# Conditioned transformer block: modulated norms, causal attention, gated projection and MLP

A Trainium2 kernel in Tile, and a series of changes to it. Each change is traced through the code, then its result is given.

The kernel works on 16 blocks of 512 tokens (eight batches, two halves each), with D = 512 and 16 heads of 32. For each block it normalizes and modulates rows, projects queries, keys and values, attends causally, projects out under a gate, and runs a gated MLP onto the residual rows. TensorE accumulates in three `l` banks for linear work and in separate PSUM tiles for scores and weighted sums, while most linear steps use a seven-product Strassen form whose last two products run in a side generator `tail`. Python generators emit the linear steps of `plan[w]` beside the attention of block w, and a cost model with `written`, `left` and `NEVER` chooses the emission order. The framework derives slots and semaphore waits from that emission order.

## The inputs

The reference program's inputs, by name, type and shape:

~~~text
x: float32 [8, 1024, 512]
cond_1024: float32 [8, 512]
L0_cond_Wqkv: float32 [512, 1536]
L0_cond_Wproj: float32 [512, 512]
L0_cond_bproj: float32 [512]
L0_cond_W1: float32 [512, 2048]
L0_cond_b1: float32 [2048]
L0_cond_W2: float32 [2048, 512]
L0_cond_b2: float32 [512]
L0_cond_g1: float32 [512]
L0_cond_be1: float32 [512]
L0_cond_g2: float32 [512]
L0_cond_be2: float32 [512]
L0_cond_Wada: float32 [512, 3072]
L0_cond_bada: float32 [3072]
~~~

## The kernel

This version passes the check below. Parts that the changes do not touch are left out, as marked.

~~~python
from contextlib import ExitStack
import concourse.bass as bass
import concourse.tile as tile
from concourse import mybir
from concourse.bass import ts
from concourse.masks import make_causal_mask, make_identity
from concourse._compat import with_exitstack
F32 = mybir.dt.float32
BF16 = mybir.dt.bfloat16
AF = mybir.ActivationFunctionType
ALU = mybir.AluOpType
AX = mybir.AxisListType
PSUM = bass.MemoryType.PSUM
H = 16
EPS = 1e-5
MASKED = -1e30
@with_exitstack
def kernel_body(
    ctx: ExitStack,
    tc: tile.TileContext,
    x: bass.AP,
    cond: bass.AP,
# ... lines 23 to 36 left out
):
    nc = tc.nc
    B, T, D = x.shape
    HD = W1.shape[1]
    P = 128
    hd = D // H
    scale = float(hd) ** -0.5
    TB = 512
    NTT = TB // P
    NHALF = T // TB
    NC = D // P
    NF = HD // P
    HPG = P // hd
    NMOD = 6 * NC
    NQ = HD // D
    HB = D // 2
    RING = 9
    const = ctx.enter_context(tc.tile_pool(name="const", bufs=1))
    wp = ctx.enter_context(tc.tile_pool(name="wp", bufs=RING))
    kvp = ctx.enter_context(tc.tile_pool(name="kvp", bufs=3))
    act = ctx.enter_context(tc.tile_pool(name="act", bufs=2))
    xrp = ctx.enter_context(tc.tile_pool(name="xrp", bufs=1))
    pp = ctx.enter_context(tc.tile_pool(name="pp", bufs=1))
    rowp = ctx.enter_context(tc.tile_pool(name="rowp", bufs=1))
    tmp = ctx.enter_context(tc.tile_pool(name="tmp", bufs=2))
    small = ctx.enter_context(tc.tile_pool(name="small", bufs=2))
    kept = ctx.enter_context(tc.tile_pool(name="kept", bufs=1, space=bass.MemoryType.DRAM))
    ps_st = ctx.enter_context(tc.tile_pool(name="ps_st", bufs=1, space=PSUM))
    ps_po = ctx.enter_context(tc.tile_pool(name="ps_po", bufs=1, space=PSUM))
    ps_l = ctx.enter_context(tc.tile_pool(name="ps_l", bufs=1, space=PSUM))
    ctx.enter_context(tc.manual_schedule())
    blocks = [(b, h) for b in range(B) for h in range(NHALF)]
    NB = len(blocks)
# ... lines 70 to 73 left out
    NEVER = float("inf")
    SYNC, PIPE, SWITCH, TABLE = 100, 250, 150, 1283
    COLUMN = 0.84
    table = [None]
    spent = [0.0]
    def due(reads=(), writes=()):
        t = 0.0
        for k in reads:
            t = max(t, written.get(k, 0.0))
        for k in writes:
            t = max(t, left.get(k, 0.0))
        return t
    def note(engine, ns, reads=(), writes=(), port=False):
        start = max(now[engine], due(reads, writes))
        if port:
            start = max([start] + [b for a, b in pool_spans if a <= start < b])
        end = start + ns
        now[engine] = end
        if engine == "POOL":
            pool_spans.append((start, end))
            del pool_spans[:-16]
        for k in reads:
            left[k] = max(left.get(k, 0.0), end + SYNC)
        for k in writes:
            written[k] = end + SYNC
        return end
    def note_pe(ns, form, reads=(), writes=()):
        now["PE"] = max(now["PE"], due(reads, writes))
        if shape[0] != form:
            shape[0] = form
            now["PE"] += SWITCH
        note("PE", ns, reads)
        spent[0] += ns
        for k in writes:
            written[k] = now["PE"] + PIPE
    def note_act(ns, func, reads=(), writes=()):
        if func is not None and table[0] != func:
            table[0] = func
            ns += TABLE
        note("ACT", ns, reads, writes)
    def exp_table():
        if table[0] != "exp":
            nc.scalar.preload_act_table_set("natural_log_exp_and_others")
    def sooner(reads, writes, dve, act):
        t = due(reads, writes)
        return "DVE" if max(now["DVE"], t) + dve <= max(now["ACT"], t) + act else "ACT"
# ... lines 120 to 132 left out
    banks = [ps_l.tile([P, TB], F32, tag=f"l{i}", name=f"bank_{i}") for i in range(3)]
    live = [False] * len(banks)
    BANK = "a bank"
    def bank_at():
        free = [left.get(("l", i), 0.0) for i in range(3) if not live[i]]
        return min(free, default=NEVER)
    def lin_bank():
# ... lines 140 to 144 left out
        return i
    def copy_out(dst, bank, src, writes=(), last=True):
        key = ("l", bank)
        if sooner([key], writes, 690, 585) == "DVE":
            nc.vector.tensor_copy(dst, src)
            note("DVE", 690, [key], writes)
        else:
            nc.scalar.copy(dst, src)
            note_act(585, None, [key], writes)
        live[bank] = not last
    def combine_out(out, bank, src, other, reads=(), writes=(), op=ALU.add, last=True):
        nc.vector.tensor_tensor(out, src, other, op)
        note("DVE", 690, [("l", bank), *reads], writes)
        live[bank] = not last
    def matmul(ps, lhsT, rhs, start, stop, reads=(), bank=None):
        if len(rhs.shape) == 3:
            ps = ps.rearrange("p (a n) -> p a n", a=rhs.shape[1])
        for j in range(HPG):
            r = slice(j * hd, (j + 1) * hd)
            columns = lhsT[:, j, :] if len(lhsT.shape) == 3 else lhsT[:, r]
            nc.tensor.matmul(
                ps[r], columns, rhs, start=start, stop=stop, skip_group_check=True
            )
        n = 1
        for d in rhs.shape[1:]:
            n *= d
        note_pe(2 * COLUMN * n, "columns", reads, [] if bank is None else [("l", bank)])
    SQ = 32
    def token_tile(columns, i, n):
        if is_turned(f"m{n}"):
            return columns.rearrange("p (a t r) -> p t a r", t=2, r=SQ)[:, i]
        return columns[:, ts(i, P)]
    def row_tiles_of(rows, n):
        if is_turned(f"m{n}"):
            tiles = rows.rearrange("(h a t r) d -> h t a r d", h=2, t=2, r=SQ)
            return [tiles[i // 2, i % 2] for i in range(NTT)]
        return [rows[ts(i, P), :] for i in range(NTT)]
    MM = 853
    TR = 108
    def rows_of(w, i, k):
        r0 = (i * NC + k) * P
        return w[r0 : r0 + P, :]
    def quarter(w, i, kh, fh):
        r0, f0 = kh * HB, i * D + fh * HB
        if w is W2:
            r0, f0 = kh * (HD // 2) + i * HB, fh * HB
        return w[r0 : r0 + HB, f0 : f0 + HB].rearrange("(k p) n -> p k n", p=P)
    def mlp_steps(n):
        return [("u", n, i) for i in range(NQ)] + [("d", n, part) for part in range(4)]
    plan = {
        -1: [("mod", 1), ("turn",), ("mod", 0), ("sums", "k", 0), ("at", 0)]
        + [("load_xa", 1), ("sums", "q", 0), ("k", 0), ("norm_a", 1), ("q", 0), ("columns",)]
        + [("sums", "v", 0), ("at", 1), ("v", 0)],
        0: [("load_xa", 2), ("preps",), ("k", 1), ("norm_a", 2), ("gates", "a"), ("q", 1)]
        + [("mod", 4), ("at", 2), ("v", 1), ("mod", 3), ("gates", "m")],
    }
    late, downs = [], []
    for w in range(1, NB):
        n = w - 1
        m = mlp_steps(n)
        even = blocks[n][1] == 0
        rows_a = [("rows", blocks[n][0], "a")] if even else []
        rows_m = [("rows", blocks[n][0], "m")] if even else []
        at = [("at", w + 2)] if w + 2 < NB else []
        ups = m[:1] + ([("load_xa", w + 2)] if w + 2 < NB else []) + m[1:3]
        ups += ([("norm_a", w + 2)] if w + 2 < NB else []) + m[3:4] + at
        head = rows_a + [("load_xr", n)]
        if w == 1:
            steps = head + [("k", w + 1), ("proj", n), ("mt", n), ("q", w + 1)]
        elif w == 2:
            steps = downs[2:] + [("v", w)] + head + [("proj", n), ("mt", n), ("q", w + 1), ("k", w + 1)]
        elif w < NB - 1:
            steps = late + head + [("v", w), ("proj", n), ("mt", n)] + downs + [("q", w + 1), ("k", w + 1)]
        else:
            steps = late + head + [("v", w), ("proj", n), ("mt", n)] + downs
        cut = m[2] if blocks[w][1] == 0 else None
        i = ups.index(cut) if cut in ups else len(ups)
        plan[w] = steps + rows_m + ups[:i]
        late, downs = ups[i:], m[4:]
        if w == 1:
            plan[w] += downs[:2]
        if w == NB - 1:
            plan[w] += late + downs[:2]
            downs = downs[2:]
    n = NB - 1
    plan[NB] = [("load_xr", n), downs[0], ("beside", ("proj", n)), downs[1], ("mt", n)] + mlp_steps(n)
    plain_proj = (NB - 2, NB - 1)
    kept_sums = {}
    column_source = {"k": (Wqkv, 1), "q": (Wqkv, 0), "v": (Wqkv, 2)}
# ... lines 234 to 240 left out
    ORDER = ("A11", "A12", "S2", "S1", "S3", "S4", "A22")
    DOWN_ORDER = (("A11", "S1"), ("S4", "A12"), ("S2",), ("S3", "A22"))
    AT = {"A11": (0, 0), "A12": (1, 0), "A22": (1, 1)}
    FULL = {"A11": (0, 0), "A12": (1, 0), "A21": (0, 1), "A22": (1, 1)}
    RAW = ((0, 0), (1, 0), (0, 1), (1, 1))
    GATES = {"a": (2, bproj), "m": (5, None)}
    def raw_step(step):
        return step[0] in ("k", "q", "v") and step[1] == 0
# ... lines 249 to 280 left out
    def planned_time(w):
        parts = sum(8 * MM * len(DOWN_ORDER[step[2]]) for step in plan[w] if step[0] == "d")
        return parts + sum(costs.get(step[0], 0) for step in plan[w])
    ring, used, taken = [], set(), [0]
    queue_free = [0.0]
    def fetch(upto=NEVER):
        while len(ring) < min(len(order), upto) and (len(ring) < RING or len(ring) - RING in used):
# ... lines 288 to 292 left out
            w = wp.tile([P, D], F32, tag="w", name=f"w_{i}")
# ... lines 294 to 301 left out
    def take(count):
        i = taken[0]
        taken[0] += count
        return list(range(i, taken[0]))
    def piece(i):
        fetch()
        assert len(ring) > i
        return ring[i]
    def release(*indices):
        used.update(indices)
        fetch()
    def halves(i):
        return piece(i).rearrange("p (k n) -> p k n", n=HB)
    cond_sb = tmp.tile([P, TB], F32, tag="y", name="cond_sb")[:B, :]
    nc.sync.dma_start(cond_sb, cond)
    def is_turned(key):
        n = int(key[1:])
        return n >= 4 if key[0] == "a" else 4 <= n < NB - 1
    def row_tile(name):
        return tmp.tile([P, NTT, D], F32, tag="hat", name=name, bufs=1)
    def load_x(n):
        b, h = blocks[n]
        rows = row_tile(f"hat_{n}")
        if is_turned(f"a{n}"):
            for a in range(P // SQ):
                r0 = h * TB + a * P
                nc.sync.dma_start(
                    rows[a * SQ : (a + 1) * SQ, :, :],
                    x[b, r0 : r0 + P, :].rearrange("(t r) d -> r t d", r=SQ),
                )
        else:
            for t in range(NTT):
                nc.sync.dma_start(rows[:, t, :], x[b, h * TB + t * P : h * TB + (t + 1) * P, :])
        return [rows[:, t, :] for t in range(NTT)]
    x_pre = {0: load_x(0)}
    ada = {}
    for i in (1, 0):
        ada[i] = act.tile([P, NC, TB], F32, tag="hT", name=f"ada_{i}", bufs=NQ)
# ... lines 340 to 344 left out
    cond_act = tmp.tile([P, TB], F32, tag="top", name="cond_act", bufs=1)[:B, :]
# ... lines 346 to 350 left out
    for some in row_sets:
        count = sum(n for _, n in some)
        rows = tmp.tile([P, TB], F32, tag="y", name=f"rows_{first_row}")[:count, :P]
# ... lines 354 to 363 left out
    ident = const.tile([P, P], F32, tag="ident", name="ident")
    make_identity(nc, ident)
    condT = const.tile([P, NC, hd], F32, tag="condT", name="condT")
    nc.gpsimd.memset(condT, 0.0)
    eps = const.tile([P, 1], F32, tag="eps", name="eps")
    nc.gpsimd.memset(eps, EPS)
    mask = const.tile([P, 2 * P], F32, tag="mask", name="mask")
    for i in range(2):
        make_causal_mask(nc, mask[:, ts(i, P)], MASKED)
    ones = const.tile([P, P], F32, tag="ones", name="ones")
    nc.gpsimd.memset(ones, 1.0)
    minus_ones = const.tile([P, P], BF16, tag="minus_ones", name="minus_ones")
    nc.gpsimd.memset(minus_ones, -1.0)
    mcols = const.tile([P, NTT, P], BF16, tag="mcols", name="mcols")
# ... lines 378 to 382 left out
    cols = const.tile([P, first_row], F32, tag="cols", name="cols")
# ... lines 384 to 392 left out
    NORMS = {1: ("a", O_G1, O_BE1, 0), 4: ("m", O_G2, O_BE2, 3)}
    def modulation(i):
# ... lines 395 to 414 left out
        flat = small.tile([P, P], F32, tag="flat", name=f"flat_{i}", bufs=1)
# ... lines 416 to 423 left out
        if i in NORMS:
            name, o_g, o_b, shift_at = NORMS[i]
            gain = const.tile([P, NC, B], F32, tag=f"gain{name}", name=f"gain{name}")
            shift = const.tile([P, NC, B], F32, tag=f"shift{name}", name=f"shift{name}")
            grown = small.tile([P, NC, B], F32, tag="grown", name=f"grown_{name}")
# ... lines 429 to 434 left out
        else:
            gain, shift = columns_of["a" if i == 0 else "m"]
            combine_out(shift, bank, pm, shift)
    def half(i, size):
        return slice(i * size, (i + 1) * size)
    def spread(o):
        return cols[:, o : o + NC].unsqueeze(2).to_broadcast([P, NC, B])
    gate_rows = {}
    kept_rows = {}
    def gates(kind):
# ... lines 445 to 447 left out
        b_gate = tmp.tile([P, D], F32, tag="y", name=f"b_gate_{kind}")[:B, :]
        nc.sync.dma_start(b_gate, bada[i * D : (i + 1) * D].unsqueeze(0).to_broadcast([B, D]))
        if bias is not None:
            b_out = tmp.tile([P, D], F32, tag="y", name=f"b_out_{kind}")[:B, :]
# ... lines 452 to 471 left out
        for name, row in made:
            kept_rows[name] = kept.tile([B, D], F32, tag=f"kept_{name}", name=f"kept_{name}")
            nc.sync.dma_start(kept_rows[name], row)
    def gate_broadcasts(b, kind):
        for name in [name for name in (f"g{kind}", f"gb{kind}") if name in kept_rows]:
            row = rowp.tile([P, D], F32, tag=f"row{name}", name=f"row_{name}_{b}")
            nc.sync.dma_start(row, kept_rows[name][b : b + 1, :].to_broadcast([P, D]))
            gate_rows[name] = row
    jobs = []
    def add_job(job, reads, first=False):
        at = sum(1 for other in jobs if other[2]) if first else len(jobs)
        jobs.insert(at, (job, reads, first))
    def run_jobs(everything=False):
        while jobs and (
            everything or (now["DVE"] <= now["PE"] and due(jobs[0][1]) <= now["PE"])
        ):
            jobs.pop(0)[0]()
    transfers = []
    def run_transfers(everything=False):
        while transfers:
            i = min(range(len(transfers)), key=lambda i: transfers[i][0])
            if not everything and max(queue_free[0], transfers[i][0]) > now["PE"]:
                return
            ready, transfer = transfers.pop(i)
            queue_free[0] = max(queue_free[0], now["PE"], ready) + 700
            transfer()
    pool_jobs = []
    def run_pool_jobs(everything=False):
        while pool_jobs and (
            everything or (now["POOL"] <= now["PE"] and due(pool_jobs[0][1]) <= now["PE"])
        ):
            pool_jobs.pop(0)[0]()
    excursions = []
    alone = [True]
    def excursion(job, reads, first=False):
        if alone[0]:
            job()
        else:
            excursions.insert(0 if first else len(excursions), (job, reads))
    def run_excursions(limit=None):
        n = len(excursions) if limit is None else min(limit, len(excursions))
        for _ in range(n):
            excursions.pop(0)[0]()
    def hurry():
        while jobs and due(jobs[0][1]) <= now["PE"] + 500:
            jobs.pop(0)[0]()
        while excursions and due(excursions[0][1]) <= now["PE"] + 500:
            excursions.pop(0)[0]()
    hats, last_rows = {}, []
    def normalize(tiles, key, sources):
        for t in range(NTT):
            written["hat", key, t] = NEVER
        mv = small.tile([P, NTT, 2], F32, tag="mv", name=f"mv_{key}")
        rstd = small.tile([P, NTT], F32, tag="rstd", name=f"rstd_{key}")
        offset = small.tile([P, NTT], F32, tag="offset", name=f"offset_{key}")
        got = []
        def statistics(t):
            st = small.tile([P, nc.vector.BN_STATS_DIM], F32, tag="st", name=f"st_{key}_{t}")
# ... lines 530 to 560 left out
    def normalize_tile(xt, key, t, source):
        mv = small.tile([P, 2], F32, tag="mv1", name=f"mv_{key}_{t}")
        rstd = small.tile([P, 1], F32, tag="rstd1", name=f"rstd_{key}_{t}")
        offset = small.tile([P, 1], F32, tag="offset1", name=f"offset_{key}_{t}")
        st = small.tile([P, nc.vector.BN_STATS_DIM], F32, tag="st", name=f"st_{key}_{t}")
# ... lines 566 to 584 left out
    def turn_first():
        st = ps_st.tile([P, HPG, TB], F32, tag="st", name="st_turned")
        for t in range(NTT):
            yield [("hat", "a0", t)], []
            for c in range(NC):
                nc.tensor.transpose(st[:, c, ts(t, P)], hats["a0"][t][:, ts(c, P)], ident)
                note_pe(TR, "whole", [("hat", "a0", t)], ["st"])
        first_turned.append(st)
    def turn_rows(key, tiles, xm):
        squares = xm.rearrange("p c (j r) -> p (c j) r", r=P)
        there = kept.tile([D, TB], F32, tag=f"turned_{key[0]}{int(key[1:]) % 2}", name=f"turned_{key}")
        def turn(t):
            nc.vector.transpose(
                squares[:, :, ts(t, SQ)], tiles[t].rearrange("p (k r) -> p k r", r=SQ)
            )
            note("DVE", 700, [("hat", key, t)], [])
            if t == NTT - 1:
                ready = now["DVE"] + SYNC
                for a in range(P // SQ):
                    transfers.append((ready, lambda a=a: put(a)))
                transfers.append((ready + 5000, get))
        def put(a):
            nc.sync.dma_start(
                there[:, ts(a, P)].rearrange("(k r) n -> r k n", r=SQ),
                squares[a * SQ : (a + 1) * SQ, :, :],
            )
        def get():
            nc.sync.dma_start(xm, there.rearrange("(c p) n -> p c n", p=P))
            written["spread", key] = queue_free[0] + 5000
        written["spread", key] = NEVER
        for t in range(NTT):
            add_job(lambda t=t: turn(t), [("hat", key, t)])
    def modulated(key, gain, shift, b, guards):
# ... lines 618 to 622 left out
        xm = act.tile([P, NC, TB], F32, tag="xm", name=f"xm_{key}")
        sums = act.tile([P, 3, 2, HB], F32, tag="t", name=f"t_{key}")
        one, two = slice(0, 2), slice(2, 4)
        left_half, right_half = slice(0, HB), slice(HB, TB)
        part = {
            "B11": xm[:, one, left_half],
            "B21": xm[:, two, left_half],
            "B22": xm[:, two, right_half],
            "T1": xm[:, one, right_half],
            "T2": sums[:, 0, :, :],
            "T3": sums[:, 1, :, :],
            "T4": sums[:, 2, :, :],
        }
        if rows_turned and key[0] == "m":
            tokens = xm.rearrange("p c (a h n) -> p c h a n", h=2, n=2 * SQ)
            part["B11"], part["T1"] = tokens[:, one, 0], tokens[:, one, 1]
            part["B21"], part["B22"] = tokens[:, two, 0], tokens[:, two, 1]
            for i, t in enumerate(("T2", "T3", "T4")):
                part[t] = sums[:, i, :, :].rearrange("p c (a n) -> p c a n", n=2 * SQ)
        xm_of[key] = part
        at = {t: (key, t) for t in part}
        turned = first_turned.pop() if key == "a0" else None
        if rows_turned:
            turn_rows(key, got, xm)
            yield [("spread", key)], []
        for c in range(NC):
# ... lines 649 to 692 left out
    def accumulate(pairs, reads=(), close=True):
        yield reads, [BANK]
        bank = lin_bank()
        for i, (lhsT, rhs) in enumerate(pairs):
            if i:
                yield [], []
            matmul(banks[bank], lhsT, rhs, i == 0, close and i == len(pairs) - 1, reads, bank)
        return bank
    qTs, kTs, vs = {}, {}, {}
    projected, keyed, valued = set(), set(), set()
    xm_of, hTs, hidden = {}, {}, set()
    SUMS = (("S1", "A21", "A22", ALU.add), ("S2", "S1", "A11", ALU.subtract),
            ("S3", "A11", "A21", ALU.subtract), ("S4", "A12", "S2", ALU.subtract))
    LABEL = {id(Wqkv): "qkv", id(W1): "up", id(W2): "down", id(Wproj): "proj"}
    def keep(w, i, a, piece):
        at = kept.tile([P, D], F32, tag=f"kept_{LABEL[id(w)]}_{i}_{a}", name=f"kept_{LABEL[id(w)]}_{i}_{a}")
        kept_sums[id(w), i, a] = at
        nc.sync.dma_start(at, piece)
    def weight_sums(step, part):
        w, i = source_of(step)
        stage = act.tile([P, NC, TB], F32, tag="hT", name=f"sums_{step[0]}_{i}", bufs=NQ)
# ... lines 714 to 721 left out
    IN_PLACE = (("A22", "A21", "A22", ALU.add, "S1"), ("A21", "A11", "A21", ALU.subtract, "S3"),
                ("A11", "A22", "A11", ALU.subtract, "S2"), ("A12", "A12", "A11", ALU.subtract, "S4"))
    def preparation():
        todo = [(Wproj, 0)] + [(w, i) for w in (W1, W2) for i in range(NQ)]
        loaded = []
        def load(w, i):
            stage = act.tile([P, NC, TB], F32, tag="hT", name=f"prep_{LABEL[id(w)]}_{i}", bufs=NQ)
# ... lines 729 to 746 left out
    prepared = [None]
    def run_preparation(everything=False):
        while prepared[0] is not None:
            if not everything and (
# ... lines 751 to 759 left out
    def sum_weights(step):
        at = take(4)
        part = {kf: halves(j) for kf, j in zip(RAW, at)}
        w = weight_sums(step, part)
        w.update({a: part[kf] for a, kf in AT.items()})
        summed[step] = at, w
    tail_key = [None]
    def strassen(step, x, dest, target, row, done, put=None, after={}):
# ... lines 768 to 776 left out
        def product(a, t, bank=None):
            start = bank is None
            reads = [(x, t)] + ([("sums", *step, a)] if raw and a[0] == "S" else [])
            for i in range(2):
                for k in range(2):
# ... lines 782 to 786 left out
                    else:
                        yield reads, [("l", bank)]
                    if a in at_of and a not in w:
                        w[a] = halves(at_of[a])
                    first, second = w[a][:, k, :], xm_of[x][t][:, k, :]
                    if x[0] == "p":
                        lhsT, rhs = token_tile(second, i, int(x[1:])), first
                    else:
                        lhsT, rhs = (second, first) if row else (first, second)
                        lhsT = lhsT[:, ts(i, P)]
                    matmul(
                        banks[bank][:, ts(i, HB)], lhsT, rhs,
                        start and i + k == 0, k == 1, reads, bank,
                    )
            if a in at_of:
# ... lines 802 to 805 left out
        def blocks_of(bank):
            return banks[bank].rearrange("p (i n) -> p i n", n=HB)
# ... lines 808 to 814 left out
        def partial(kind):
            return tmp.tile([P, 2, HB], F32, tag=kind, name=f"{kind}_{name}", bufs=1)
# ... lines 817 to 839 left out
        def tail():
            yield from product("S4", "B22", c)
            place(0, 1, c, u2, [k2])
            yield from product("A22", "T4", d)
            place(1, 0, d, u2, [k2])
            if raw:
                release(*at)
            written[key] = 0.0
            done()
        written[key] = NEVER
        tail_key[0] = key
        start(tail())
    def key_tag(n):
        return "odd_kT" if n % 2 else f"even_kT_{n // 2 % 2}"
    def project_T(step, store, pool, tag, done):
        n = step[1]
        if tag == "kT":
            dst = pool.tile([P, NC, TB], F32, tag=key_tag(n), name=f"{tag}_{n}", bufs=1)
        else:
            dst = pool.tile([P, NC, TB], F32, tag=tag, name=f"{tag}_{n}")
        store[n] = dst
        yield from strassen(
            step,
            f"a{n}",
            lambda f, t: dst[:, half(f, 2), half(t, HB)],
            (tag, n),
            False,
            done,
        )
    def project_v(step):
        n = step[1]
        yield [("free for v", n)], []
        def valued_now():
            valued.add(n)
            written["v done", n] = 0.0
        v = kvp.tile([P, NTT, D], F32, tag="v", name=f"v_{n}", bufs=2)
# ... lines 876 to 885 left out
    y_count, y_keys = [0], {}
    def y_key(kind, new=False):
        if kind not in y_keys or new:
            y_keys[kind] = ("y", y_count[0] % 2)
            y_count[0] += 1
        return y_keys[kind]
    LANDING = 10000
    def add_to(xt, other, reads, writes, op=ALU.add):
        either(xt, xt, other, op, [*reads, *writes], writes)
    def half_sums(n, t):
# ... lines 896 to 910 left out
        if t == "T2":
            part[t] = tmp.tile([P, 2, HB], F32, tag="t2", name=f"t2_{n}", bufs=1)
# ... lines 913 to 916 left out
    def project_half(n):
# ... lines 918 to 926 left out
        def put(f, t, bank, ps, other, reads, last):
            c = half(f, HB)
            y = tmp.tile([P, 2, HB], F32, tag="y", name=f"y_{n}_{f}_{t}", bufs=2)
# ... lines 930 to 937 left out
        def done():
            run_pool_jobs(True)
            normalize([residual[n][:, t, :] for t in range(NTT)], f"m{n}", [("xr", n, t) for t in range(NTT)])
            written["normal", n] = 0.0
        after = {"B11": lambda: half_sums(n, "T3"), "B21": lambda: half_sums(n, "T4")}
        yield from strassen(("proj", n), f"p{n}", None, None, True, done, put, after)
    def project_out(n):
        at = take(NC)
        yield [("attended", n)], []
        attT = qTs[n]
        tiles = [residual[n][:, t, :] for t in range(NTT)]
        for t, xt in enumerate(tiles):
            xt_job = lambda t=t, xt=xt: add_to(xt, gate_rows["gba"], [("row", "gba")], [("xr", n, t)])
            pool_jobs.append((xt_job, [("xr", n, t)]))
        last = n == NB - 1
        begun = []
        def tokens(c, t):
            return token_tile(attT[:, c, half(t // 2, HB)], t % 2, n)
        def begin(t):
            bank = yield from accumulate(
                [(tokens(c, t), piece(at[c])) for c in range(NC - 1)], [("att", n)], False
            )
            begun.append(bank)
        for t, xt in enumerate(tiles):
            if last:
                while len(begun) <= max(t, 1):
                    yield from begin(len(begun))
                bank = begun[t]
                yield [("att", n, t)], []
                matmul(
                    banks[bank], tokens(NC - 1, t), piece(at[NC - 1]), False, True,
                    [("att", n, t)], bank,
                )
            else:
                bank = yield from accumulate(
                    [(tokens(c, t), piece(at[c])) for c in range(NC)], [("att", n)]
                )
            y = tmp.tile([P, D], F32, tag="y", name=f"y_{n}_{t}", bufs=2)
            ky = y_key("proj", True)
            combine_out(y, bank, banks[bank], gate_rows["ga"], [("row", "ga")], [ky], ALU.mult)
            if last:
                run_pool_jobs(True)
# ... lines 980 to 993 left out
    def up(step):
# ... lines 995 to 1003 left out
        def finished():
            if q == NQ - 1:
                written["m used", n] = 0.0
            excursion(gelu, [("h", n, q)], first=True)
# ... lines 1008 to 1010 left out
        hT = act.tile([P, NC, TB], F32, tag="hT", name=f"hT_{n}_{q}", bufs=NQ)
# ... lines 1012 to 1021 left out
    def settle(n, f, t, y, ky):
        c = half(f, HB)
        gate = gate_rows["gm"][:, c].unsqueeze(1).to_broadcast([P, 2, HB])
        keys = [("xr", n, 2 * t), ("xr", n, 2 * t + 1)]
        add_to(y, gate, [("row", "gm")], [ky], ALU.mult)
        add_to(residual[n][:, half(t, 2), c], y, [ky], keys)
    def store(n, t):
        b, h = blocks[n]
        rows = row_tiles_of(out[b, h * TB : (h + 1) * TB, :], n)
        for i in (2 * t, 2 * t + 1):
            nc.sync.dma_start(rows[i], residual[n][:, i, :])
        stored[n + 1] = max(stored.get(n + 1, 0.0), due([("xr", n, 2 * t), ("xr", n, 2 * t + 1)]))
    def down(n, part):
        left_half, right_half = slice(0, HB), slice(HB, TB)
        at = iter(take(NQ * len(DOWN_ORDER[part])))
        places = {
            "B11": (0, left_half), "B12": (0, right_half),
            "B21": (1, left_half), "B22": (1, right_half),
        }
# ... lines 1041 to 1048 left out
        def product(operand):
# ... lines 1050 to 1052 left out
            for i in range(NQ):
                p = next(at)
                for k in range(2):
                    c = 2 * i + k
                    hT = hTs[n, 2 * kh + c // NC][:, c % NC, tokens]
                    for m in range(2):
# ... lines 1059 to 1061 left out
                        else:
                            yield [], []
                        matmul(
                            banks[bank][:, ts(m, HB)], token_tile(hT, m, n), halves(p)[:, k, :],
                            c + m == 0, c == 2 * NQ - 1, reads, bank,
                        )
                release(p)
            return bank, banks[bank].rearrange("p (i n) -> p i n", n=HB)
        def last_product(u3, next_pieces):
            kh, tokens = places["B21"]
            c = half(1, HB)
            gate = gate_rows["gm"][:, c]
# ... lines 1074 to 1079 left out
            for m in range(2):
# ... lines 1081 to 1092 left out
                y = tmp.tile([P, HB], F32, tag="y", name=f"y_last_{m}")
# ... lines 1094 to 1100 left out
        def stage(kind, tag, bufs=1):
            return tmp.tile([P, 2, HB], F32, tag=tag, name=f"{kind}_d_{n}", bufs=bufs)
        def key(kind):
            return {"u1": "p1", "u3": "p1", "u5": "u4", "u2": "u2"}.get(kind) or y_key(kind)
# ... lines 1105 to 1155 left out
    def perform(step):
# ... lines 1157 to 1163 left out
        elif kind == "gates":
            yield from gates(step[1])
        elif kind == "load_xa":
            x_pre[step[1]] = load_x(step[1])
            written["x", f"a{step[1]}"] = now["PE"] + 6000
        elif kind == "load_xr":
            n = step[1]
            b, h = blocks[n]
            if n % 2:
                yield [("free for xr", n)], []
                spare = key_tag(min(n + 3, NB))
                xr = kvp.tile([P, NTT, D], F32, tag=spare, name=f"xr_{n}", bufs=1)
            else:
                xr = xrp.tile([P, NTT, D], F32, tag="xr", name=f"xr_{n}")
            residual[n] = xr
            for t, rows in enumerate(row_tiles_of(x[b, h * TB : (h + 1) * TB, :], n)):
                nc.sync.dma_start(xr[:, t, :], rows)
                landed = max(now["PE"], stored.get(n - 1, 0.0)) + LANDING + 700 * t
                written["xr", n, t] = landed
        elif kind == "norm_a":
            key = f"a{step[1]}"
            normalize(x_pre.pop(step[1]), key, [("x", key)] * NTT)
        elif kind == "at":
            n = step[1]
            guards = [("m used", n - 3)] if n > 2 else [("v done", 0)] if n == 2 else []
# ... lines 1189 to 1191 left out
        elif kind == "sums":
            sum_weights(step[1:])
        elif kind == "mt":
            n = step[1]
            guards = [("v done", n + 1)]
            start(modulated(f"m{n}", *columns_of["m"], blocks[n][0], guards))
        elif kind == "k":
            yield [("free for k", step[1])], []
            yield from project_T(step, kTs, kvp, "kT", lambda: keyed.add(step[1]))
        elif kind == "q":
            yield from project_T(step, qTs, act, "qT", lambda: projected.add(step[1]))
        elif kind == "v":
            yield from project_v(step)
        elif kind == "preps":
            prepared[0] = [preparation(), 0.0]
            written["prepared up"] = written["prepared"] = NEVER
# ... lines 1208 to 1217 left out
    def linear(windows):
        for w in windows:
            for step in plan[w]:
                yield from perform(step)
# ... lines 1222 to 1230 left out
    def start(it):
        thread = [it, None]
        sides.append(thread)
        advance(thread)
# ... lines 1235 to 1240 left out
    def threads():
        return sides + ([main] if main[0] is not None else [])
    def linear_wait():
        return min((wait_of(thread[1]) for thread in threads()), default=NEVER)
    def work():
        if linear_wait() == NEVER:
            run_jobs(True)
            run_excursions()
            run_transfers(True)
        if linear_wait() == NEVER:
            run_preparation(True)
        assert linear_wait() < NEVER
        before = spent[0]
        advance(min(threads(), key=lambda thread: wait_of(thread[1])))
        done_linear[0] += spent[0] - before
        run_jobs()
# ... lines 1257 to 1259 left out
    def drain():
        while threads():
            work()
    done_linear = [0.0]
    def open_main(windows, rate):
        main[0] = linear(windows)
        stream["due"] = done_linear[0] = 0.0
        stream["rate"] = rate
        advance(main)
    def until(condition):
        while not condition():
            work()
    def step_aside(reads, writes):
        while threads():
            if linear_wait() == NEVER:
                hurry()
            own, other = wait_of((reads, writes)), linear_wait()
            if done_linear[0] < stream["due"]:
                if other > own + 100:
# ... lines 1279 to 1288 left out
    TRIANGLE = [[0], [1, 3], [2]]
# ... lines 1290 to 1305 left out
    def weight_units(n, g):
        h = blocks[n][1]
        whole = [[(k, 0, TB, g)] for k in range(h * NTT)]
        for tri in TRIANGLE:
            parts, at = [], 0
            for i in tri:
                parts.append((h * NTT + i, at, TB - i * P, g))
                at += TB - i * P
            if tri == [2]:
                if g % 2:
                    continue
                parts.append((parts[0][0], at, TB - 2 * P, g + 1))
            whole.append(parts)
        return whole
# ... lines 1320 to 1328 left out
    def keys_of(n, kh):
        return kTs[n - blocks[n][1] + kh]
    def diagonals(parts, sc):
        if parts[-1][4] == parts[0][4]:
            first, span = parts[0][3] - P, len(parts) * P
            return span, sc[:, :, first : first + span]
        return 2 * P, sc.rearrange("p j (a c) -> p j a c", c=2 * P)[:, :, :, P:]
    def scores(n, g, parts):
        h = blocks[n][1]
        for gg in {part[4]: None for part in parts}:
            if (n, gg) not in maxima:
                maxima[n, gg] = small.tile([P, 2, NTT, HPG], F32, tag="mx", name=f"mx_{n}_{gg}")
        reads = [("qT", n), ("kT", n - h + parts[0][1])]
        if (
            linear_wait() > 3000
            and not any(live)
            and wait_of((reads, ["st"])) > wait_of((reads, [BANK])) + 1000
        ):
            scores_by_heads(n, g, parts, reads)
        else:
            scores_at_once(n, g, parts, reads)
        if units[unit_at[0] + 1 :] == [] or units[unit_at[0] + 1][:2] != (n, g):
            split_maxima(n, g, h)
# ... lines 1352 to 1383 left out
    def scores_at_once(n, g, parts, reads):
        h = blocks[n][1]
        step_aside(reads, ["st"])
        sc = ps_st.tile([P, HPG, TB], F32, tag="st", name=f"sc_{n}_{g}_{parts[0][0]}_{parts[0][1]}")
# ... lines 1388 to 1411 left out
    def split_maxima(n, g, h):
# ... lines 1413 to 1416 left out
        rest = small.tile([P, NTT, HPG], F32, tag="rest", name=f"rest_{n}_{g}")
# ... lines 1418 to 1433 left out
    def maxima_rows():
        while rows_due:
# ... lines 1436 to 1446 left out
            row = tmp.tile([P, TB], BF16, tag="mrow", name=f"mrow_{n}_{g}")
# ... lines 1448 to 1454 left out
    def weights_T(n, g, parts):
# ... lines 1456 to 1459 left out
        st = ps_st.tile([P, HPG, TB], F32, tag="st", name=f"st_{n}_{g}_{parts[0][0]}")
# ... lines 1461 to 1486 left out
        pT = pp.tile([P, HPG, TB], F32, tag=f"p{slot}", name=f"pT_{n}_{g}_{parts[0][0]}")
# ... lines 1488 to 1505 left out
    def weigh(n, g, parts, pT, slot, last):
# ... lines 1507 to 1509 left out
        if parts[0][0] == 0:
            outs[n, g] = ps_po.tile([P, TB], F32, tag="o", name=f"po_{n}_{g}")
# ... lines 1512 to 1525 left out
    def finish(n, g):
        run_jobs(True)
        acc, slot = totals.pop((n, g))
        more = unadded if (n, g) == first_end else []
        step_aside([("acc", n, g), *(("p", slot) for *_, slot in more)], [BANK])
        bank = lin_bank()
        terms = [(0, TB, acc, slot)] + [(c0, w, pT, slot) for parts, pT, slot in more for _, c0, w, _ in parts]
        for i, (c0, w, term, held) in enumerate(terms):
            for j in range(HPG):
                r = slice(j * hd, (j + 1) * hd)
                nc.tensor.matmul(
                    banks[bank][r, TB - w :], ones[:, :hd], term[:, j, c0 : c0 + w],
                    start=i == 0, stop=i == len(terms) - 1, skip_group_check=True,
                )
            note_pe(2 * COLUMN * w, "columns", [("acc", n, g), ("p", held)], [("l", bank)])
        free_p.extend([slot, *(held for *_, held in more)])
        top = tmp.tile([P, TB], F32, tag="top", name=f"top_{n}_{g}", bufs=1)
        rec = tmp.tile([P, TB], F32, tag="rec", name=f"rec_{n}_{g}", bufs=1)
        kr = "rec"
        exp_table()
        nc.scalar.activation(rec, banks[bank], AF.Ln)
        note_act(585, "exp", [("l", bank)], [kr])
        live[bank] = False
        nc.scalar.copy(top, outs.pop((n, g)))
        note_act(585, None, ["po"], ["top"])
        def invert(some=slice(0, TB)):
            exp_table()
            nc.scalar.activation(rec[:, some], rec[:, some], AF.Exp, scale=-1.0)
            note_act(170 + 0.84 * (some.stop - some.start), "exp", [kr], [kr])
        if (n, g) == groups[-1]:
            for i in range(NTT):
                some = slice(i * P, (i + 1) * P)
                invert(some)
                nc.vector.tensor_tensor(qTs[n][:, g, some], top[:, some], rec[:, some], ALU.mult)
                note("DVE", 200, [kr, "top"], [("att", n, i)])
            return
        if (n, g) == first_end:
            invert()
            nc.vector.tensor_tensor(qTs[n][:, g, :], top, rec, ALU.mult)
            note("DVE", 700, [kr, "top"], [("att", n)], port=True)
            written["attended", n] = 0.0
            return
        if g == 2 and n not in plain_proj:
            half_sums(n, "T1")
        invert()
        if n == NB - 1 and g == NC - 2:
            nc.vector.tensor_tensor(qTs[n][:, g, :], top, rec, ALU.mult)
            note("DVE", 700, [kr, "top"], [("att", n)], port=True)
        else:
            either(qTs[n][:, g, :], top, rec, ALU.mult, [kr, "top"], [("att", n)])
        if g == NC - 1:
            written["attended", n] = 0.0
# ... lines 1578 to 1593 left out
    def attend():
        previous = None
        for n in range(NB):
# ... lines 1597 to 1599 left out
            for g in range(NC):
# ... lines 1601 to 1603 left out
                for k in range(n_slots):
                    upto = len(units)
                    if nxt < len(groups):
# ... lines 1607 to 1610 left out
                        if k == n_slots - 1 and nxt + 1 < len(groups):
                            upto += max(1, len(score_units(*groups[nxt + 1])) // n_slots)
                    slots.append((g, k, n_slots, upto))
            mine += sum(score_need(*unit) for unit in units[unit_at[0] : slots[-1][3]])
            stream["rate"] = planned_time(n) / mine * (0.7 if n == 0 else 1.0)
            written["free for k", n + 2 if n % 2 else n + 1] = 0.0
            written["free for k", n + 1] = 0.0
            written["free for xr", n - 1] = 0.0
            for g, k, n_slots, upto in slots:
                if (n, g) == groups[-1]:
                    margin[0] = -2000
                parts = weight_units(n, g)[k]
                while rows_due and any((n, part[3]) not in m_rows for part in parts):
                    maxima_rows()
                pT, slot = weights_T(n, g, parts)
# ... lines 1626 to 1664 left out
        if last:
            finish(n, g)
    def next_scores():
        until(lambda: units[unit_at[0]][0] in projected & keyed)
        scores(*units[unit_at[0]])
        unit_at[0] += 1
    def pace(ns):
        stream["due"] += ns * stream["rate"]
    def exp_need(parts):
        used = parts[-1][1] + parts[-1][2]
        return 600 + 900 * used / TB
    def score_need(n, g, parts):
        ns = 300 + sum(100 + 2100 * w / TB for _, _, _, w, _ in parts)
        return ns + (150 + 550 * len(parts) if parts[0][1] == blocks[n][1] else 0)
    needs = sum(exp_need(parts) for n in range(NB) for g in range(NC) for parts in weight_units(n, g))
    needs += sum(score_need(*unit) for unit in units)
    for n in range(NB):
        written["free for xr", n] = 0.0 if n == NB - 1 else NEVER
        written["attended", n] = NEVER
        written["v done", n] = NEVER
        written["m used", n] = NEVER
        if n > 1:
            written["free for v", n] = NEVER
        if n > 2:
            written["free for k", n] = NEVER
    for t in range(NTT):
        written["att", NB - 1, t] = NEVER
    ident_b = const.tile([P, P], BF16, tag="ident_b", name="ident_b")
# ... lines 1693 to 1696 left out
    b2_rows = const.tile([P, 2, HB], F32, tag="b2_rows", name="b2_rows")
# ... lines 1698 to 1716 left out
_INS = [
# ... lines 1718 to 1733 left out
_OUTS = [((8, 1024, 512), "float32")]
def kernel(**inputs):
# ... lines 1736 to 1742 left out
    for name in _INS:
        a = _np.ascontiguousarray(inputs[name])
        arrays[f"in_{name}_dram"] = a
        args.append(
            nc.dram_tensor(
# ... lines 1748 to 1750 left out
    for i, (shape, dtype) in enumerate(_OUTS):
        dt = _mybir.dt.from_np(_np.dtype(dtype))
        args.append(nc.dram_tensor(f"out_{i}_dram", shape, dt, kind="ExternalOutput").ap())
# ... lines 1754 to 1759 left out
~~~

## The check

Each version is built for the chip and then run in the instruction-level simulator with its race detector on. The run must end, and the outputs must be finite and agree with the reference within bounds. A version can fail by a data race (a PSUM bank conflict among them), a semaphore race, a deadlock, NaN or inf, wrong values, a read of memory that it has not written, or a refusal by the build. The simulator fills memory that was never written with NaN and refuses most reads of bytes that still belong to an earlier tile. Tile gives a tile its slot at its first write; tiles of one tag take their slots in the order in which the code first writes them, while other ready work may be reordered; a deadlock over slots is found when the kernel is built.

## Change 1, to the kernel above

This one passes the check and is taken as given; a later change starts from it.

~~~diff
--- before.py
+++ after.py
@@ -314,9 +314,9 @@
         return piece(i).rearrange("p (k n) -> p k n", n=HB)
     cond_sb = tmp.tile([P, TB], F32, tag="y", name="cond_sb")[:B, :]
     nc.sync.dma_start(cond_sb, cond)
+    SQ = 32
     def is_turned(key):
-        n = int(key[1:])
-        return n >= 4 if key[0] == "a" else 4 <= n < NB - 1
+        return key[0] == "a" and int(key[1:]) >= 4
     def row_tile(name):
         return tmp.tile([P, NTT, D], F32, tag="hat", name=name, bufs=1)
     def load_x(n):
@@ -488,11 +488,10 @@
             jobs.pop(0)[0]()
     transfers = []
     def run_transfers(everything=False):
-        while transfers:
-            i = min(range(len(transfers)), key=lambda i: transfers[i][0])
-            if not everything and max(queue_free[0], transfers[i][0]) > now["PE"]:
-                return
-            ready, transfer = transfers.pop(i)
+        while transfers and (
+            everything or max(queue_free[0], transfers[0][0]) <= now["PE"]
+        ):
+            ready, transfer = transfers.pop(0)
             queue_free[0] = max(queue_free[0], now["PE"], ready) + 700
             transfer()
     pool_jobs = []
@@ -592,7 +591,7 @@
         first_turned.append(st)
     def turn_rows(key, tiles, xm):
         squares = xm.rearrange("p c (j r) -> p (c j) r", r=P)
-        there = kept.tile([D, TB], F32, tag=f"turned_{key[0]}{int(key[1:]) % 2}", name=f"turned_{key}")
+        there = kept.tile([D, TB], F32, tag=f"turned_{int(key[1:]) % 2}", name=f"turned_{key}")
         def turn(t):
             nc.vector.transpose(
                 squares[:, :, ts(t, SQ)], tiles[t].rearrange("p (k r) -> p k r", r=SQ)
~~~

## Change 2, on top of change 1

This one passes the check and is taken as given; some later changes start from it.

~~~diff
--- before.py
+++ after.py
@@ -157,28 +157,15 @@
         note("DVE", 690, [("l", bank), *reads], writes)
         live[bank] = not last
     def matmul(ps, lhsT, rhs, start, stop, reads=(), bank=None):
-        if len(rhs.shape) == 3:
-            ps = ps.rearrange("p (a n) -> p a n", a=rhs.shape[1])
         for j in range(HPG):
             r = slice(j * hd, (j + 1) * hd)
-            columns = lhsT[:, j, :] if len(lhsT.shape) == 3 else lhsT[:, r]
             nc.tensor.matmul(
-                ps[r], columns, rhs, start=start, stop=stop, skip_group_check=True
+                ps[r, :], lhsT[:, r], rhs, start=start, stop=stop, skip_group_check=True
             )
         n = 1
         for d in rhs.shape[1:]:
             n *= d
         note_pe(2 * COLUMN * n, "columns", reads, [] if bank is None else [("l", bank)])
-    SQ = 32
-    def token_tile(columns, i, n):
-        if is_turned(f"m{n}"):
-            return columns.rearrange("p (a t r) -> p t a r", t=2, r=SQ)[:, i]
-        return columns[:, ts(i, P)]
-    def row_tiles_of(rows, n):
-        if is_turned(f"m{n}"):
-            tiles = rows.rearrange("(h a t r) d -> h t a r d", h=2, t=2, r=SQ)
-            return [tiles[i // 2, i % 2] for i in range(NTT)]
-        return [rows[ts(i, P), :] for i in range(NTT)]
     MM = 853
     TR = 108
     def rows_of(w, i, k):
@@ -632,12 +619,6 @@
             "T3": sums[:, 1, :, :],
             "T4": sums[:, 2, :, :],
         }
-        if rows_turned and key[0] == "m":
-            tokens = xm.rearrange("p c (a h n) -> p c h a n", h=2, n=2 * SQ)
-            part["B11"], part["T1"] = tokens[:, one, 0], tokens[:, one, 1]
-            part["B21"], part["B22"] = tokens[:, two, 0], tokens[:, two, 1]
-            for i, t in enumerate(("T2", "T3", "T4")):
-                part[t] = sums[:, i, :, :].rearrange("p c (a n) -> p c a n", n=2 * SQ)
         xm_of[key] = part
         at = {t: (key, t) for t in part}
         turned = first_turned.pop() if key == "a0" else None
@@ -788,13 +769,9 @@
                     if a in at_of and a not in w:
                         w[a] = halves(at_of[a])
                     first, second = w[a][:, k, :], xm_of[x][t][:, k, :]
-                    if x[0] == "p":
-                        lhsT, rhs = token_tile(second, i, int(x[1:])), first
-                    else:
-                        lhsT, rhs = (second, first) if row else (first, second)
-                        lhsT = lhsT[:, ts(i, P)]
+                    lhsT, rhs = (second, first) if row else (first, second)
                     matmul(
-                        banks[bank][:, ts(i, HB)], lhsT, rhs,
+                        banks[bank][:, ts(i, HB)], lhsT[:, ts(i, P)], rhs,
                         start and i + k == 0, k == 1, reads, bank,
                     )
             if a in at_of:
@@ -950,11 +927,9 @@
             pool_jobs.append((xt_job, [("xr", n, t)]))
         last = n == NB - 1
         begun = []
-        def tokens(c, t):
-            return token_tile(attT[:, c, half(t // 2, HB)], t % 2, n)
         def begin(t):
             bank = yield from accumulate(
-                [(tokens(c, t), piece(at[c])) for c in range(NC - 1)], [("att", n)], False
+                [(attT[:, c, ts(t, P)], piece(at[c])) for c in range(NC - 1)], [("att", n)], False
             )
             begun.append(bank)
         for t, xt in enumerate(tiles):
@@ -964,12 +939,12 @@
                 bank = begun[t]
                 yield [("att", n, t)], []
                 matmul(
-                    banks[bank], tokens(NC - 1, t), piece(at[NC - 1]), False, True,
+                    banks[bank], attT[:, NC - 1, ts(t, P)], piece(at[NC - 1]), False, True,
                     [("att", n, t)], bank,
                 )
             else:
                 bank = yield from accumulate(
-                    [(tokens(c, t), piece(at[c])) for c in range(NC)], [("att", n)]
+                    [(attT[:, c, ts(t, P)], piece(at[c])) for c in range(NC)], [("att", n)]
                 )
             y = tmp.tile([P, D], F32, tag="y", name=f"y_{n}_{t}", bufs=2)
             ky = y_key("proj", True)
@@ -1026,9 +1001,9 @@
         add_to(residual[n][:, half(t, 2), c], y, [ky], keys)
     def store(n, t):
         b, h = blocks[n]
-        rows = row_tiles_of(out[b, h * TB : (h + 1) * TB, :], n)
         for i in (2 * t, 2 * t + 1):
-            nc.sync.dma_start(rows[i], residual[n][:, i, :])
+            r0 = h * TB + i * P
+            nc.sync.dma_start(out[b, r0 : r0 + P, :], residual[n][:, i, :])
         stored[n + 1] = max(stored.get(n + 1, 0.0), due([("xr", n, 2 * t), ("xr", n, 2 * t + 1)]))
     def down(n, part):
         left_half, right_half = slice(0, HB), slice(HB, TB)
@@ -1061,7 +1036,7 @@
                         else:
                             yield [], []
                         matmul(
-                            banks[bank][:, ts(m, HB)], token_tile(hT, m, n), halves(p)[:, k, :],
+                            banks[bank][:, ts(m, HB)], hT[:, ts(m, P)], halves(p)[:, k, :],
                             c + m == 0, c == 2 * NQ - 1, reads, bank,
                         )
                 release(p)
@@ -1175,8 +1150,9 @@
             else:
                 xr = xrp.tile([P, NTT, D], F32, tag="xr", name=f"xr_{n}")
             residual[n] = xr
-            for t, rows in enumerate(row_tiles_of(x[b, h * TB : (h + 1) * TB, :], n)):
-                nc.sync.dma_start(xr[:, t, :], rows)
+            for t in range(NTT):
+                r0 = h * TB + t * P
+                nc.sync.dma_start(xr[:, t, :], x[b, r0 : r0 + P, :])
                 landed = max(now["PE"], stored.get(n - 1, 0.0)) + LANDING + 700 * t
                 written["xr", n, t] = landed
         elif kind == "norm_a":
~~~

## Change 3, to the kernel above

~~~diff
--- before.py
+++ after.py
@@ -965,12 +965,12 @@
                 bank = begun[t]
                 yield [("att", n, t)], []
                 matmul(
-                    banks[bank], tokens(NC - 1, t), piece(at[NC - 1]), False, True,
+                    banks[bank], attT[:, NC - 1, ts(t, P)], piece(at[NC - 1]), False, True,
                     [("att", n, t)], bank,
                 )
             else:
                 bank = yield from accumulate(
-                    [(tokens(c, t), piece(at[c])) for c in range(NC)], [("att", n)]
+                    [(attT[:, c, ts(t, P)], piece(at[c])) for c in range(NC)], [("att", n)]
                 )
             y = tmp.tile([P, D], F32, tag="y", name=f"y_{n}_{t}", bufs=2)
             ky = y_key("proj", True)
~~~

The change replaces two uses of `tokens` in `project_out` with direct `ts(t, P)` slices of `attT`, leaving `begin` as it was. Two things are to be checked: whether for the last block `begin` and the closing `matmul` select the same tokens for one bank, and whether for block `NB - 2` the slices follow the row order that `row_tiles_of` gives `residual`.

`begin` runs only under `last`, for n = 15. `is_turned("m15")` asks 4 <= 15 < 15, which is False, so `tokens(c, t)` starts at column 256(t // 2) + 128(t % 2) = 128t. `attT[:, NC - 1, ts(t, P)]` starts at 128t too. All four chunks of one bank select the same tokens, and block 15 keeps its values.

Block 14 is in `plain_proj` and takes the `else` branch, and `is_turned("m14")` is True. `load_xr` fills `xr[:, t, :]` through `row_tiles_of`, so partition 32a + r of tile t holds token 256(t // 2) + 64a + 32(t % 2) + r. The new slice puts attention token 128t + 32a + r on that partition. On partition 32 of tile 0, residual token 64 meets attention token 32.

The orders agree only for a = 0 in even tiles and a = 3 in odd tiles, which is 128 rows of 512. `y` carries this order beside `xt`, and `store` writes the tiles back through `row_tiles_of`. Block 14 is (7, 0), so 384 rows of `out[7, 0:512]` receive another token's attention.

Verdict: it gives wrong values.

Result: the version gave wrong values.

~~~text
output 0 (8, 1024, 512): relative error 1.470e-01 (under 2e-2 is asked for); farthest at (7, 158, 289): -2.7452056407928467 for 8.483142852783203
~~~

## Change 4, on top of change 2

~~~diff
--- before.py
+++ after.py
@@ -185,36 +185,33 @@
         0: [("load_xa", 2), ("preps",), ("k", 1), ("norm_a", 2), ("gates", "a"), ("q", 1)]
         + [("mod", 4), ("at", 2), ("v", 1), ("mod", 3), ("gates", "m")],
     }
-    late, downs = [], []
+    late = []
     for w in range(1, NB):
         n = w - 1
         m = mlp_steps(n)
         even = blocks[n][1] == 0
         rows_a = [("rows", blocks[n][0], "a")] if even else []
         rows_m = [("rows", blocks[n][0], "m")] if even else []
-        at = [("at", w + 2)] if w + 2 < NB else []
-        ups = m[:1] + ([("load_xa", w + 2)] if w + 2 < NB else []) + m[1:3]
-        ups += ([("norm_a", w + 2)] if w + 2 < NB else []) + m[3:4] + at
-        head = rows_a + [("load_xr", n)]
-        if w == 1:
-            steps = head + [("k", w + 1), ("proj", n), ("mt", n), ("q", w + 1)]
-        elif w == 2:
-            steps = downs[2:] + [("v", w)] + head + [("proj", n), ("mt", n), ("q", w + 1), ("k", w + 1)]
-        elif w < NB - 1:
-            steps = late + head + [("v", w), ("proj", n), ("mt", n)] + downs + [("q", w + 1), ("k", w + 1)]
+        own = m[:1] + ([("load_xa", w + 2)] if w + 2 < NB else []) + m[1:3]
+        own += [("norm_a", w + 2)] if w + 2 < NB else []
+        if w == NB - 1:
+            steps = late[:1] + [("load_xr", n)] + rows_a + [("proj", n), ("mt", n)] + late[1:]
+            steps += [("v", w)] + rows_m + own + m[3:6]
+            late = m[6:]
         else:
-            steps = late + head + [("v", w), ("proj", n), ("mt", n)] + downs
-        cut = m[2] if blocks[w][1] == 0 else None
-        i = ups.index(cut) if cut in ups else len(ups)
-        plan[w] = steps + rows_m + ups[:i]
-        late, downs = ups[i:], m[4:]
-        if w == 1:
-            plan[w] += downs[:2]
-        if w == NB - 1:
-            plan[w] += late + downs[:2]
-            downs = downs[2:]
+            steps = late + [("v", w), ("load_xr", n)] + rows_a + [("proj", n), ("k", w + 1)]
+            if w == 1:
+                steps = [("load_xr", n)] + rows_a + [("k", w + 1), ("proj", n)]
+            steps += [("mt", n), ("q", w + 1)] + rows_m + own
+            at = [("at", w + 2)] if w + 2 < NB else []
+            if blocks[w][1] == 0:
+                late = m[3:4] + at + m[4:]
+            else:
+                steps += m[3:4] + at + m[4:6]
+                late = m[6:]
+        plan[w] = steps
     n = NB - 1
-    plan[NB] = [("load_xr", n), downs[0], ("beside", ("proj", n)), downs[1], ("mt", n)] + mlp_steps(n)
+    plan[NB] = [("load_xr", n), late[0], ("beside", ("proj", n)), late[1], ("mt", n)] + mlp_steps(n)
     plain_proj = (NB - 2, NB - 1)
     kept_sums = {}
     column_source = {"k": (Wqkv, 1), "q": (Wqkv, 0), "v": (Wqkv, 2)}
@@ -679,7 +676,7 @@
             matmul(banks[bank], lhsT, rhs, i == 0, close and i == len(pairs) - 1, reads, bank)
         return bank
     qTs, kTs, vs = {}, {}, {}
-    projected, keyed, valued = set(), set(), set()
+    projected, valued = set(), set()
     xm_of, hTs, hidden = {}, {}, set()
     SUMS = (("S1", "A21", "A22", ALU.add), ("S2", "S1", "A11", ALU.subtract),
             ("S3", "A11", "A21", ALU.subtract), ("S4", "A12", "S2", ALU.subtract))
@@ -825,14 +822,9 @@
         written[key] = NEVER
         tail_key[0] = key
         start(tail())
-    def key_tag(n):
-        return "odd_kT" if n % 2 else f"even_kT_{n // 2 % 2}"
     def project_T(step, store, pool, tag, done):
         n = step[1]
-        if tag == "kT":
-            dst = pool.tile([P, NC, TB], F32, tag=key_tag(n), name=f"{tag}_{n}", bufs=1)
-        else:
-            dst = pool.tile([P, NC, TB], F32, tag=tag, name=f"{tag}_{n}")
+        dst = pool.tile([P, NC, TB], F32, tag=tag, name=f"{tag}_{n}")
         store[n] = dst
         yield from strassen(
             step,
@@ -1143,10 +1135,8 @@
         elif kind == "load_xr":
             n = step[1]
             b, h = blocks[n]
-            if n % 2:
-                yield [("free for xr", n)], []
-                spare = key_tag(min(n + 3, NB))
-                xr = kvp.tile([P, NTT, D], F32, tag=spare, name=f"xr_{n}", bufs=1)
+            if n == NB - 2:
+                xr = kvp.tile([P, NTT, D], F32, tag="kT", name=f"xr_{n}")
             else:
                 xr = xrp.tile([P, NTT, D], F32, tag="xr", name=f"xr_{n}")
             residual[n] = xr
@@ -1172,7 +1162,7 @@
             start(modulated(f"m{n}", *columns_of["m"], blocks[n][0], guards))
         elif kind == "k":
             yield [("free for k", step[1])], []
-            yield from project_T(step, kTs, kvp, "kT", lambda: keyed.add(step[1]))
+            yield from project_T(step, kTs, kvp, "kT", lambda: None)
         elif kind == "q":
             yield from project_T(step, qTs, act, "qT", lambda: projected.add(step[1]))
         elif kind == "v":
@@ -1590,7 +1580,6 @@
             stream["rate"] = planned_time(n) / mine * (0.7 if n == 0 else 1.0)
             written["free for k", n + 2 if n % 2 else n + 1] = 0.0
             written["free for k", n + 1] = 0.0
-            written["free for xr", n - 1] = 0.0
             for g, k, n_slots, upto in slots:
                 if (n, g) == groups[-1]:
                     margin[0] = -2000
@@ -1640,7 +1629,7 @@
         if last:
             finish(n, g)
     def next_scores():
-        until(lambda: units[unit_at[0]][0] in projected & keyed)
+        until(lambda: units[unit_at[0]][0] in projected)
         scores(*units[unit_at[0]])
         unit_at[0] += 1
     def pace(ns):
@@ -1654,7 +1643,6 @@
     needs = sum(exp_need(parts) for n in range(NB) for g in range(NC) for parts in weight_units(n, g))
     needs += sum(score_need(*unit) for unit in units)
     for n in range(NB):
-        written["free for xr", n] = 0.0 if n == NB - 1 else NEVER
         written["attended", n] = NEVER
         written["v done", n] = NEVER
         written["m used", n] = NEVER
~~~

The change reorders `plan`, puts all keys under one `kT` tag with three buffers, gives only `xr` of block `NB - 2` a `kT` slot, and drops `keyed` and `free for xr`. Two things are to be checked: whether a block in `projected` always has its `kTs` tile fully written, and whether each `kT` or `xr` slot's last reader is emitted before that slot's next first write.

`plan[-1]` lists `k` 0 before `q` 0, and `plan[0]` lists `k` 1 before `q` 1. Windows 1 to 14 put `("k", w + 1)` ahead of `("mt", n), ("q", w + 1)`. `linear` performs steps in sequence, so the key's main part is emitted first. Its `tail` is recorded by `written[key] = NEVER` and `tail_key[0] = key`; the tail's end sets `written[key]` to 0.0. Both tail placements read `u2`, a one-buffer tag that the next `strassen` call writes for itself. A placement emitted behind that write would still hold the slot that the write waits for, and under `manual_schedule` the build would stop with a deadlock, and the version it starts from, which runs `k` straight after `q` over the same tag, passes; so the key's tail is through before the query's. `projected` is filled by the query's `done`, and then `kTs` is whole.

Tag `kT` has three buffers, and `kT_{w+1}`, made in window w, follows `kT_{w-2}`, whose readers are blocks w - 2 and w - 1 at most. `xr_14` is the seventeenth tile and follows `kT_13`, read by block 13 alone. In `xrp`, `late` puts the remaining `d` steps of block n - 1 before `load_xr` n in windows 2 to 14. Window 15 runs the `d` steps of block 13 before `plan[16]` loads `xr_15`. Each slot's readers therefore precede its next writer.

Verdict: it passes the check.

Result: the version passed the check.

## Change 5, on top of change 2

~~~diff
--- before.py
+++ after.py
@@ -1172,7 +1172,7 @@
             start(modulated(f"m{n}", *columns_of["m"], blocks[n][0], guards))
         elif kind == "k":
             yield [("free for k", step[1])], []
-            yield from project_T(step, kTs, kvp, "kT", lambda: keyed.add(step[1]))
+            yield from project_T(step, kTs, kvp, "kT", lambda: None)
         elif kind == "q":
             yield from project_T(step, qTs, act, "qT", lambda: projected.add(step[1]))
         elif kind == "v":
@@ -1640,7 +1640,7 @@
         if last:
             finish(n, g)
     def next_scores():
-        until(lambda: units[unit_at[0]][0] in projected & keyed)
+        until(lambda: units[unit_at[0]][0] in projected)
         scores(*units[unit_at[0]])
         unit_at[0] += 1
     def pace(ns):
~~~

The change stops filling `keyed` and lets `next_scores` wait for `projected` alone, with `plan` left as it was. Two things are to be checked: whether `plan` completes each block's `k` step before its `q` step adds the block to `projected`, and whether `scores` finds every `kTs` tile that `keys_of` names present and fully written when it emits its reads.

For w = 3, `steps` ends in `downs + [("q", w + 1), ("k", w + 1)]`, so `linear` performs `q` 4 and then `k` 4. `projected.add(step[1])` is the `done` of `q` 4, called at the end of its `tail`. The seven products of `k` 4 are a separate, later step. Membership of 4 in `projected` therefore says nothing about its keys.

`until` runs `work()` only while its condition is false, so it hands over once `q` 4 is done. The main generator passes to `k` 4 after `start(tail())`, where `store[n] = dst` makes `kTs[4]` present but not written. Block 4 is (2, 0), so already its first unit reads `kTs[4]`, and quarters (0, 1) and (1, 0) are placed only in `tail`.

`key_tag(4)` is `even_kT_0`, one buffer, and `load_xr` gave `xr_1` the same tag through `key_tag(min(1 + 3, NB))`. A score matmul emitted before a quarter's placement has no earlier write to wait for and reads bytes that still belong to `xr_1`. A chip would use residual rows as keys.

Verdict: it reads memory that it has not written, or goes out of bounds.

Result: the version read memory that it had not written, or went out of bounds.

~~~text
RuntimeError: Attempt to read data for sbuf tensor kT_4_8140 (id: 639) accessed memory that's potentially conflicting with
  - xr_1_4862 (line 1149, id: 394)
~~~

## Change 6, to the kernel above

~~~diff
--- before.py
+++ after.py
@@ -1665,7 +1665,7 @@
         if last:
             finish(n, g)
     def next_scores():
-        until(lambda: units[unit_at[0]][0] in projected & keyed)
+        until(lambda: units[unit_at[0]][0] in projected)
         scores(*units[unit_at[0]])
         unit_at[0] += 1
     def pace(ns):
~~~

The change makes `next_scores` wait for `projected` alone, while the `k` step still fills `keyed`. Two things are to be checked: whether `step_aside` on `("kT", ...)` holds `scores` back until both the main part and the `tail` of that key projection are emitted, and whether `plan` orders `k` and `q` so that `projected` implies a written `kTs` tile.

For block 4, `reads` holds `("qT", 4)` and `("kT", 4)`. `due` takes `written.get(k, 0.0)`, so an absent key counts as ready, and `note` stores the finite time `end + SYNC`. In `strassen`, `written[key] = NEVER` stands beside `start(tail())`, behind the products of the main part. While `k` 4 is still in that part, `step_aside` has a time estimate and no gate, so it does not hold `scores` back.

Window 3 lists `downs + [("q", w + 1), ("k", w + 1)]`: the query comes first. `projected` receives 4 from the end of `q` 4's `tail`, and `until` stops advancing the stream there. `keyed.add` still marks the end of `k` 4, but the condition no longer asks for it.

Block 4 has h = 0, so its first units read `kTs[4]`. That tile's slot is `even_kT_0`, which `load_xr` had given to `xr_1`, since `key_tag(min(1 + 3, NB))` is `key_tag(4)`. The four quarters of `kT_4` are placed one by one, the last two in `tail`. Reads emitted before that meet residual rows of `xr_1`, which a chip would take for keys.

Verdict: it reads memory that it has not written, or goes out of bounds.

Result: the version read memory that it had not written, or went out of bounds.

~~~text
RuntimeError: Attempt to read data for sbuf tensor kT_4_8140 (id: 639) accessed memory that's potentially conflicting with
  - xr_1_4862 (line 1175, id: 394)
~~~

## Change 7, to the kernel above

~~~diff
--- before.py
+++ after.py
@@ -198,36 +198,33 @@
         0: [("load_xa", 2), ("preps",), ("k", 1), ("norm_a", 2), ("gates", "a"), ("q", 1)]
         + [("mod", 4), ("at", 2), ("v", 1), ("mod", 3), ("gates", "m")],
     }
-    late, downs = [], []
+    late = []
     for w in range(1, NB):
         n = w - 1
         m = mlp_steps(n)
         even = blocks[n][1] == 0
         rows_a = [("rows", blocks[n][0], "a")] if even else []
         rows_m = [("rows", blocks[n][0], "m")] if even else []
-        at = [("at", w + 2)] if w + 2 < NB else []
-        ups = m[:1] + ([("load_xa", w + 2)] if w + 2 < NB else []) + m[1:3]
-        ups += ([("norm_a", w + 2)] if w + 2 < NB else []) + m[3:4] + at
-        head = rows_a + [("load_xr", n)]
-        if w == 1:
-            steps = head + [("k", w + 1), ("proj", n), ("mt", n), ("q", w + 1)]
-        elif w == 2:
-            steps = downs[2:] + [("v", w)] + head + [("proj", n), ("mt", n), ("q", w + 1), ("k", w + 1)]
-        elif w < NB - 1:
-            steps = late + head + [("v", w), ("proj", n), ("mt", n)] + downs + [("q", w + 1), ("k", w + 1)]
+        own = m[:1] + ([("load_xa", w + 2)] if w + 2 < NB else []) + m[1:3]
+        own += [("norm_a", w + 2)] if w + 2 < NB else []
+        if w == NB - 1:
+            steps = late[:1] + [("load_xr", n)] + rows_a + [("proj", n), ("mt", n)] + late[1:]
+            steps += [("v", w)] + rows_m + own + m[3:6]
+            late = m[6:]
         else:
-            steps = late + head + [("v", w), ("proj", n), ("mt", n)] + downs
-        cut = m[2] if blocks[w][1] == 0 else None
-        i = ups.index(cut) if cut in ups else len(ups)
-        plan[w] = steps + rows_m + ups[:i]
-        late, downs = ups[i:], m[4:]
-        if w == 1:
-            plan[w] += downs[:2]
-        if w == NB - 1:
-            plan[w] += late + downs[:2]
-            downs = downs[2:]
+            steps = late + [("v", w), ("load_xr", n)] + rows_a + [("proj", n), ("k", w + 1)]
+            if w == 1:
+                steps = [("load_xr", n)] + rows_a + [("k", w + 1), ("proj", n)]
+            steps += [("mt", n), ("q", w + 1)] + rows_m + own
+            at = [("at", w + 2)] if w + 2 < NB else []
+            if blocks[w][1] == 0:
+                late = m[3:4] + at + m[4:]
+            else:
+                steps += m[3:4] + at + m[4:6]
+                late = m[6:]
+        plan[w] = steps
     n = NB - 1
-    plan[NB] = [("load_xr", n), downs[0], ("beside", ("proj", n)), downs[1], ("mt", n)] + mlp_steps(n)
+    plan[NB] = [("load_xr", n), late[0], ("beside", ("proj", n)), late[1], ("mt", n)] + mlp_steps(n)
     plain_proj = (NB - 2, NB - 1)
     kept_sums = {}
     column_source = {"k": (Wqkv, 1), "q": (Wqkv, 0), "v": (Wqkv, 2)}
~~~

The change rewrites how `plan` orders the steps of each window, leaving `key_tag`, `keyed`, `is_turned` and the `free for xr` guards in place. Two things are to be checked: whether each `xr` tile in a `key_tag` slot has its last `store` emitted before the next `kT` tile's first write there, and whether every guard that a step waits for is set without needing a later step.

For odd n, `xr_n` takes `key_tag(min(n + 3, NB))`, and for n up to 13 it follows `kT_{n-1}`, read by blocks n - 1 and n. `load_xr` n waits for `("free for xr", n)`, set when attention reaches block n + 1. For even w up to 12, `late` holds `u` 3, `at` and all four `d` steps of block n = w - 1. Window w + 1 performs them first, then `v`, `load_xr`, `proj` and only then `k` w + 2. So the stores of `xr_1` precede the first write of `kT_4`. `xr_13` has its `d` steps in window 15, before `plan[16]` loads `xr_15` into `even_kT_0`.

In window w, attention at block w has set `("free for k", w + 1)` and `("free for xr", w - 1)`. `at` w + 2 waits for `("m used", w - 1)`, and stands right after `m[3:4]`, the last `u` step of that block. `mt` n waits for `("v done", n + 1)`, and `v` w comes earlier in windows 2 to 14. In window 15, `mt` 14 precedes `v` 15, but `start` makes it a side thread. Main passes on to the `d` steps of block 13 and to `v` 15, neither of which needs `m14`, so no circle forms.

Verdict: it passes the check.

Result: the version passed the check.
